# A change to a kernel

A Trainium2 kernel in raw Bass. Each change is traced through the code before it is run; then its result is given, and at the end why.

## The inputs

From the reference program:

~~~python
kernel_name = 'mk_adaln_ffn_d2_seqx_r4_35e4f6'
~~~

The reference program's inputs, by name, type and shape:

~~~text
x: float32 [8, 256, 1024]
itok_B_1_14: int32 [8]
itok_B_1_7: int32 [8]
L0_cond_weight: float32 [16, 1024, 1024]
L0_ffn_gamma: float32 [1024]
L0_ffn_beta: float32 [1024]
L0_ffn_w1: float32 [1024, 1024]
L0_ffn_b1: float32 [1024]
L0_ffn_w3: float32 [1024, 1024]
L0_ffn_b3: float32 [1024]
L1_cond_weight: float32 [1024, 1024]
L1_cond_bias: float32 [1024]
L1_cond_lora_a_weights: float32 [8, 16, 1024]
L1_cond_lora_b_weights: float32 [8, 1024, 16]
L1_cond_scaling_factors: float32 [8]
L1_ffn_W_res: float32 [16, 1024]
L1_ffn_W_pre: float32 [4, 1024]
L1_ffn_W_post: float32 [4, 1024]
L1_ffn_H_res_base: float32 [4, 4]
L1_ffn_H_pre_base: float32 [4]
L1_ffn_H_post_base: float32 [4]
L1_ffn_gate: float32 [1]
L1_ffn_W_branch: float32 [256, 256]
~~~

## The kernel

This version passes the check below. Parts that the changes do not touch are left out, as marked.

~~~python
from contextlib import ExitStack
import concourse.bass as bass
from concourse import mybir
F32 = mybir.dt.float32
F32R = mybir.dt.float32r
BF16 = mybir.dt.bfloat16
I32 = mybir.dt.int32
ALU = mybir.AluOpType
ACT = mybir.ActivationFunctionType
AX = mybir.AxisListType
P = 128
LN_EPS = 1e-5
RMS_EPS = 1.1920929e-07
QMAX = 127.0
Q_FLOOR = 1e-8
ROUND = 1.5 * 2.0 ** 23
INV_TAU = 10.0
SINKHORN = 50
def adaln_ffn(nc, x_tok, x_tr, cond_w, ids_cond, ids_lora, gamma, beta, w1, b1, w3, b3, base_w, base_w_nat,
              lora_a, lora_bt, lora_b_nat, bias_row, bias_col, scaling, head_w, head_base, gate, branch_w, out):
    NB, _, NTOK, D = x_tok.shape
    KC = D // P
    PAIRS = KC // 2
    S = NTOK * P
    NT = NB * NTOK
    H2 = D // 2
    NA, RANK = lora_bt.shape[0], lora_bt.shape[1]
    NS = 4
    C = D // NS
    NH = head_w.shape[2]
    NR = NS * NS
    LO, LZ = 2 * 32, 3 * 32
    VC = 32
    GROUP = NT // 2
    HG = GROUP // 2
    MIX = 4
    HALF = NB // 2
    TQ = P // NS
    SEL_BANK = 4
    BLK = 3
    AHEAD = 4
    x1_dram = nc.dram_tensor("x1_scratch", (NT, P, D), F32).ap()
    y_dram = nc.dram_tensor("y_scratch", (NT, P, D), F32).ap()
    sw_dram = nc.dram_tensor("wscale_scratch", (2, KC, P), F32).ap()
    c_dram = nc.dram_tensor("lorahead_scratch", (NA, RANK, NH), F32).ap()
    cb_dram = nc.dram_tensor("biashead_scratch", (1, NH), F32).ap()
    def wait(eng, sem, n):
        if isinstance(n, int) and n <= 0:
            return
        eng.wait_ge(sem, n)
    with ExitStack() as ctx:
        def sb_in(c, name, shape, dt):
            return c.enter_context(nc.sbuf_tensor(name, shape, dt))
        part_s = ctx.enter_context(ExitStack())
        stage = [sb_in(part_s, f"stage{i}", [P, D], F32) for i in range(2 * KC)]
        ST = len(stage)
        bnat, vsb = stage[ST - 2], stage[ST - 1]
        part_s.close()
        part_w = ctx.enter_context(ExitStack())
        w_hi = [sb_in(part_w, f"w_hi{i}", [P, 2, D], F32R) for i in range(PAIRS)]
        w_lo = [sb_in(part_w, f"w_lo{i}", [P, 2, D], F32R) for i in range(PAIRS)]
        rest = ctx.enter_context(ExitStack())
        def sb(name, shape, dt):
            return sb_in(rest, name, shape, dt)
        def sem(name):
            return ctx.enter_context(nc.semaphore(name))
        PS = ctx.enter_context(nc.psum_tensor("PS", [P, 8, H2], F32))
        T_BANK, O_BANK, LL_BANK, LG_BANK = 4, 6, 6, 7
# ... lines 69 to 74 left out
        y = [sb(f"y{t}", [P, D], F32) for t in range(NTOK)]
        ident = sb("ident", [P, P], F32)
        av_hi = sb("av_hi", [P, KC, P], F32R)
        av_lo = sb("av_lo", [P, KC, P], F32R)
# ... lines 79 to 84 left out
        def sa(name, shape, dt):
            return sb_in(part_a, name, shape, dt)
# ... lines 87 to 133 left out
        mr = [sb(f"mr{i}", [P, NS, C], F32) for i in range(MIX)]
        sel = sb("sel", [P, NS, NS, TQ, NS], F32)
        mask = sb("mask", [P, TQ], F32)
        br = sb("br", [P, NB, NTOK * C], F32)
        post = [sb(f"post{i}", [P, P, NS], F32) for i in range(2)]
        blk = [sb(f"blk{i}", [P, NS, TQ, NS], F32) for i in range(BLK)]
        hs = sb("hs", [P, NS, GROUP, NS], F32)
        rest.close()
        part_w.close()
        ny = [sb_in(ctx, f"ny{i}", [P, NS, C], F32) for i in range(GROUP)]
        nr = [sb_in(ctx, f"nr{i}", [P, NS, C], F32) for i in range(GROUP)]
        vec_ld, bias_ld, ids_ld, ones_set = sem("vec_ld"), sem("bias_ld"), sem("ids_ld"), sem("ones_set")
        id_zero, id_set = sem("id_zero"), sem("id_set")
# ... lines 147 to 151 left out
        c_mm, c_sb, c_st = sem("c_mm"), sem("c_sb"), sem("c_st")
        wld = [sem(f"wld{i}") for i in range(PAIRS)]
        whi_done, wlo_done, l0_pair, l0_evac = sem("whi_done"), sem("wlo_done"), sem("l0_pair"), sem("l0_evac")
        ln_step, ln_sqrt, q1_done, q2_done = sem("ln_step"), sem("ln_sqrt"), sem("q1_done"), sem("q2_done")
        t1_done, e1_done, m1_done, o1_done = sem("t1_done"), sem("e1_done"), sem("m1_done"), sem("o1_done")
        t3_done, e3_done, m3_done, o3_done = sem("t3_done"), sem("e3_done"), sem("m3_done"), sem("o3_done")
        g_pre, g_act, g_step = sem("g_pre"), sem("g_act"), sem("g_step")
        xr_ld, xb3_done, x1_done = sem("xr_ld"), sem("xb3_done"), sem("x1_done")
        x1_st = [sem(f"x1_st{t}") for t in range(NTOK)]
        x1n_ld = [sem(f"x1n_ld{t}") for t in range(NTOK)]
        xt_done, xh_done, xl_done = sem("xt_done"), sem("xh_done"), sem("xl_done")
        a_ld, a_hi, a_lo, e_ld, e_hi, e_lo = sem("a_ld"), sem("a_hi"), sem("a_lo"), sem("e_ld"), sem("e_hi"), sem("e_lo")
        ll_done, f_done, ls_done = sem("ll_done"), sem("f_done"), sem("ls_done")
        l1_done, lg_done, y_ev, ss_done = sem("l1_done"), sem("lg_done"), sem("y_ev"), sem("ss_done")
        hd_step, hd_sqrt, hd_exp, xp_step = sem("hd_step"), sem("hd_sqrt"), sem("hd_exp"), sem("xp_step")
        xpT_done, xph_done, xpl_done, br_done = sem("xpT_done"), sem("xph_done"), sem("xpl_done"), sem("br_done")
        br_ev = sem("br_ev")
        y_st = [sem(f"y_st{t}") for t in range(NTOK)]
        sk_step, sk_exp = sem("sk_step"), sem("sk_exp")
        k_step = [sem(f"k_step{i}") for i in range(2)]
        my_ld = [sem(f"my_ld{i}") for i in range(MIX)]
        o_st = [sem(f"o_st{i}") for i in range(MIX)]
        sel_zero, sel_set, mask_set = sem("sel_zero"), sem("sel_set"), sem("mask_set")
        hs_mm, hs_sb, post_done, blk_done = sem("hs_mm"), sem("hs_sb"), sem("post_done"), sem("blk_done")
        pm_done, pm_ev, nblk_done, fm_done = sem("pm_done"), sem("pm_ev"), sem("nblk_done"), sem("fm_done")
        nx_ld = [sem(f"nx_ld{i}") for i in range(GROUP)]
        ny_ld = [sem(f"ny_ld{i}") for i in range(GROUP)]
        f_add, f_copy = sem("f_add"), sem("f_copy")
        n_st = sem("n_st")
        b_zero = sem("b_zero")
        gate_step, gate_exp = sem("gate_step"), sem("gate_exp")
        block = ctx.enter_context(nc.Block())
        B_LOADS = 7
        NW = 2 * KC
        NST = 3 * KC
        LN_OPS = 13
        G_OPS = 3
        HD_OPS = 14
        K_OPS = 6
        SK_OPS = 12
        B_ITERS = 12
        @block.sync
        def _(sp):
            sp.dma_start(ids[0:1, 0, :], ids_cond).then_inc(ids_ld, 16)
            sp.dma_start(ids[0:1, 1, :], ids_lora).then_inc(ids_ld, 16)
            def load_w(s, pr):
                a = sp.value_load(ids[0:1, 0, bass.ds(s, 1)], min_val=0, max_val=cond_w.shape[0] - 1)
                if s == HALF:
                    sp.wait_ge(wlo_done, pr + 1)
                else:
                    wait(sp, l0_pair, (s - 1) * PAIRS + pr + 1)
                src = cond_w[bass.ds(a, 1), :, 2 * pr:2 * pr + 2, :].rearrange("a p c n -> (a p) c n")
                sp.dma_start(w_raw[pr][:, :, :], src).then_inc(wld[pr], 16)
                xs = x_tr[s:s + 1, :, 2 * pr:2 * pr + 2, :].rearrange("a p c n -> (a p) c n")
                sp.dma_start(x_raw[pr][:, :, :], xs).then_inc(wld[pr], 16)
            def load_base(pr):
                sp.wait_ge(l0_pair, (HALF - 1) * PAIRS + pr + 1)
                sp.dma_start(w_raw[pr][:, :, :], base_w[:, 2 * pr:2 * pr + 2, :]).then_inc(wld[pr], 16)
            def load_stage(m):
                sp.dma_start(stage[m][:, :], (w1, w3)[m // KC][m % KC]).then_inc(st_ld[m], 16)
            def load_nat(c):
                sp.wait_ge(st_T, 2 * (c + 1))
                sp.dma_start(stage[c][:, :], base_w_nat[c]).then_inc(st_ld[c], 16)
            def store_scales(w):
                sp.wait_ge(st_inv, KC * (w + 1))
                with nc.allow_non_contiguous_dma(reason="1024 scales, once"):
                    sp.dma_start(sw_dram[w].rearrange("c p -> p c"), wsc[:, 1, KC * w:KC * (w + 1)]).then_inc(swst, 16)
            def load_scales(w, v):
                sp.wait_ge(swst, 16 * (w + 1))
                sp.dma_start(vecs[:, v, :], sw_dram[w:w + 1].rearrange("w c p -> w (c p)").to_broadcast([P, D])
                             ).then_inc(swld, 16)
            def load_xres(s):
                wait(sp, x1_done, NTOK * s)
                sp.dma_start(xres[:, :, :], x_tok[bass.ds(s, 1), :, :, :].rearrange("a p t n -> (a p) t n")).then_inc(xr_ld, 16)
            def store_x1(s, t):
                sp.wait_ge(x1_done, NTOK * s + t + 1)
                sp.dma_start(x1_dram[bass.ds(NTOK * s + t, 1), :, :].rearrange("a p n -> (a p) n"),
                             x1buf[t][:, :]).then_inc(x1_st[t], 16)
# ... lines 230 to 266 left out
            def step_a(s):
                load_w(s + 1, 0)
                load_w(s + 1, 1)
                store_x1(s - 2, 0)
                load_w(s + 1, 2)
                store_x1(s - 2, 1)
                load_w(s + 1, 3)
                load_xres(s - 1)
# ... lines 275 to 295 left out
            def load_x1n(b, t):
                sp.wait_ge(x1_st[t], b * 16 + 16)
                wait(sp, xt_done, b * 4 + (2 * t - 2))
                sp.dma_start(x1n[t][:, :], x1_dram[bass.ds(NTOK * b + t, 1), :, :].rearrange("a p n -> (a p) n")
                             ).then_inc(x1n_ld[t], 16)
            def load_lora(b):
                a = sp.value_load(ids[0:1, 1, bass.ds(b, 1)], min_val=0, max_val=NA - 1)
                wait(sp, a_lo, b)
                sp.dma_start(a_st[:, :, :], lora_a[bass.ds(a, 1), :, :, :].rearrange("a p c r -> (a p) c r")).then_inc(a_ld, 16)
                wait(sp, e_lo, b)
                for r in (0, 32, 64):
                    sp.dma_start(estage[r:r + RANK, 0:D], lora_bt[bass.ds(a, 1), :, :].rearrange("a r n -> (a r) n")).then_inc(e_ld, 16)
                    sp.dma_start(estage[r:r + RANK, D:D + NH], c_dram[bass.ds(a, 1), :, :].rearrange("a r n -> (a r) n")).then_inc(e_ld, 16)
                    sp.dma_start(e_scale[r:r + RANK, :], scaling[bass.ds(a, 1), :].to_broadcast([RANK, 1])).then_inc(e_ld, 16)
            def store_y(b):
                for t in range(NTOK):
                    sp.wait_ge(xp_step, 8 * b + 7 + t)
                    sp.dma_start(y_dram[bass.ds(NTOK * b + t, 1), :, :].rearrange("a p n -> (a p) n"), y[t][:, :]
                                 ).then_inc(y_st[t], 16)
            def step_b(b, first=False, last=False):
                if not first:
                    store_y(b - 1)
                if not last:
                    for t in range(NTOK):
                        load_x1n(b + 1, t)
                    load_lora(b + 1)
# ... lines 322 to 341 left out
            for b in range(1, NB - 1):
                step_b(b)
            step_b(NB - 1, last=True)
            def streams(a):
                return a.rearrange("(j t) (r c) -> (t r) j c", j=NS, r=NS)
            def load_mix(j):
                i = j % MIX
                sp.dma_start(my[i][:, :, :], streams(y_dram[j])).then_inc(my_ld[i], 16)
                sp.dma_start(mr[i][:, :, :], streams(x1_dram[j])).then_inc(my_ld[i], 16)
            def load_last_x(i):
                sp.dma_start(nr[i][:, :, :], streams(x1_dram[GROUP + i])).then_inc(nx_ld[i], 16)
            def load_last_y(i):
                sp.dma_start(ny[i][:, :, :], streams(y_dram[GROUP + i])).then_inc(ny_ld[i], 16)
            for t in range(NTOK):
                sp.wait_ge(y_st[t], 16 * (NB - 1))
            sp.wait_ge(wlo_done, PAIRS)
            for j in range(MIX):
                load_mix(j)
            sp.wait_ge(l1_done, 4 * NB)
            for i in range(GROUP):
                load_last_x(i)
            store_y(NB - 1)
            for i in range(GROUP - NTOK):
                load_last_y(i)
            for t in range(NTOK):
                sp.wait_ge(y_st[t], 16 * NB)
            for i in range(GROUP - NTOK, GROUP):
                load_last_y(i)
            for j in range(GROUP):
                sp.wait_ge(pm_ev, AHEAD + j + 1)
                sp.dma_start(streams(out[j]), mr[j % MIX][:, :, :]).then_inc(o_st[j % MIX], 16)
                if j + MIX < GROUP:
                    sp.wait_ge(o_st[j % MIX], 16 * (j // MIX + 1))
                    load_mix(j + MIX)
            for i in range(GROUP):
                if i % 2:
                    sp.wait_ge(f_copy, i // 2 + 1)
                else:
                    sp.wait_ge(f_add, i // 2 + 1)
                sp.dma_start(streams(out[GROUP + i]), nr[i][:, :, :]).then_inc(n_st, 16)
            for i in range(MIX):
                sp.wait_ge(o_st[i], GROUP // MIX * 16)
            sp.wait_ge(n_st, 16 * GROUP)
        @block.gpsimd
        def _(pool):
            nc.gpsimd.memset(ident[:, :], 0.0).then_inc(id_zero, 1)
            pool.wait_ge(id_zero, 1)
            nc.gpsimd.affine_select(out=ident[:, :], in_=ident[:, :], compare_op=ALU.not_equal, fill=1.0,
                                    base=0, pattern=[[-1, P]], channel_multiplier=1).then_inc(id_set, 1)
            def split_lo(pr):
                pool.wait_ge(whi_done, pr + 1)
                nc.gpsimd.tensor_tensor(w_lo[pr][:, :, :], w_raw[pr][:, :, :], w_hi[pr][:, :, :],
                                        ALU.subtract).then_inc(wlo_done, 1)
            def add_b3(s):
                pool.wait_ge(xr_ld, 16 * (s + 1))
                for t in range(NTOK):
                    nc.gpsimd.tensor_tensor(xres[:, t, :], xres[:, t, :], vecs[:, V_B3, :], ALU.add).then_inc(xb3_done, 1)
            pool.wait_ge(bias_ld, 16 * 2)
            for s in range(HALF - 2):
                add_b3(s)
            split_lo(0)
            split_lo(1)
            add_b3(HALF - 2)
            split_lo(2)
            split_lo(3)
            for s in range(HALF - 1, NB):
                add_b3(s)
            def lora_lo(b):
                pool.wait_ge(a_hi, b + 1)
                nc.gpsimd.tensor_tensor(av_lo[:, :, 0:RANK], a_st[:, :, :], av_hi[:, :, 0:RANK],
                                        ALU.subtract).then_inc(a_lo, 1)
            lora_lo(0)
            pool.wait_ge(xb3_done, NT)
            pool.wait_ge(o3_done, 2 * NT)
            pool.wait_ge(x1_done, NT)
            nc.gpsimd.memset(sel[:, :, :, :, :], 0.0).then_inc(sel_zero, 1)
            for b in range(1, NB):
                lora_lo(b)
        @block.scalar
        def _(act):
            def split_hi(pr):
                act.wait_ge(wld[pr], 32 * HALF + 16)
                nc.scalar.activation(w_hi[pr][:, :, :], w_raw[pr][:, :, :], ACT.Copy).then_inc(whi_done, 1)
            def evac_stage(m):
                wq = (w1q, w3q)[m // KC]
                for h in range(2):
                    act.wait_ge(st_T, 2 * m + h + 1)
                    nc.scalar.activation(wq[:, 4 * h:4 * h + 4, (m % KC) * P:(m % KC + 1) * P],
                                         PS[:, T_BANK + h, :].rearrange("p (c n) -> p c n", c=4),
                                         ACT.Identity, bias=round_c[:, 1:2]).then_inc(st_ev, 1)
            def evac_l0(s, t):
                act.wait_ge(l0_pair, PAIRS * (s + 1))
                wait(act, t1_done, 4 * (s - 1) + 2 * t + 2)
                nc.scalar.activation(hbuf[t][:, :].rearrange("p (b n) -> p b n", b=2), PS[:, 2 * t:2 * t + 2, :],
                                     ACT.Copy).then_inc(l0_evac, 1)
            def ln_root(s, t):
                j = NTOK * s + t
                act.wait_ge(ln_step, LN_OPS * j + 4)
                nc.scalar.activation(lnst[:, t, 3:4], lnst[:, t, 2:3], ACT.Sqrt).then_inc(ln_sqrt, 1)
            def quant1(s, t):
                act.wait_ge(ln_step, LN_OPS * (NTOK * s + t + 1))
                nc.scalar.activation(hbuf[t][:, :], hbuf[t][:, :], ACT.Identity, bias=round_c[:, 0:1],
                                     scale=lnst[:, t, 9:10]).then_inc(q1_done, 1)
            def gelu(s, t):
                act.wait_ge(g_pre, NTOK * s + t + 1)
                nc.scalar.activation(gbuf[t][:, :], gbuf[t][:, :], ACT.Gelu).then_inc(g_act, 1)
            def quant2(s, t):
                act.wait_ge(g_step, G_OPS * (NTOK * s + t + 1))
                nc.scalar.activation(gbuf[t][:, :], gbuf[t][:, :], ACT.Identity, bias=round_c[:, 0:1],
                                     scale=q2st[:, t, 2:3]).then_inc(q2_done, 1)
            def evac_T(s, t, which):
                done, ev = (t1_done, e1_done) if which == 1 else (t3_done, e3_done)
                if which == 1:
                    wait(act, m3_done, 4 * (s - 1) + 2 * t + 2)
                else:
                    act.wait_ge(m1_done, 4 * s + 2 * t + 2)
# ... lines 458 to 463 left out
            for m in range(KC):
                evac_stage(m)
                if m == 3:
                    for v, src in ((V_GAMMA, gamma), (V_BETA, beta)):
                        act.dma_start(vecs[:, v, :], src.to_broadcast([P, D])).then_inc(vec_ld, 16)
                    act.dma_start(hbase[:, :], head_base.to_broadcast([P, NH])).then_inc(misc_ld, 16)
                    act.dma_start(gate_c[:, 0:1], gate.to_broadcast([P, 1])).then_inc(misc_ld, 16)
            evac_l0(0, 0)
            evac_l0(0, 1)
            for v, src in ((V_B1, b1), (V_B3, b3)):
                act.dma_start(vecs[:, v, :], src.to_broadcast([P, D])).then_inc(bias_ld, 16)
            ln_root(0, 0)
            evac_stage(KC)
# ... lines 477 to 499 left out
            def composites_1():
                act.wait_ge(v_mm, KC)
                nc.scalar.activation(vsb[0:NH, :].rearrange("p (b n) -> p b n", b=2), PS[0:NH, O_BANK:O_BANK + 2, :],
                                     ACT.Copy).then_inc(v_sb, 1)
            def composites_2():
                act.wait_ge(c_mm, 2)
                nc.scalar.activation(csb[:, 0, :], PS[:, O_BANK, 0:NH], ACT.Copy).then_inc(c_sb, 1)
                nc.scalar.activation(csb[0:1, 1, :], PS[0:1, O_BANK, NH:2 * NH], ACT.Copy).then_inc(c_sb, 1)
                act.wait_ge(v_T, 1)
                act.wait_ge(ones_set, 2)
                nc.scalar.activation(av_hi[:, :, VC:VC + NH], PS[:, O_BANK + 1, 0:KC * NH].rearrange("p (c n) -> p c n", c=KC),
                                     ACT.Copy).then_inc(v_hi, 1)
            def evac_xT(b, t):
                for h in range(2):
                    act.wait_ge(xt_done, 4 * b + 2 * t + h + 1)
                    wait(act, l1_done, 4 * (b - 1) + 2 * t + 2)
                    nc.scalar.activation(xT_hi[:, 4 * h:4 * h + 4, t * P:(t + 1) * P],
                                         PS[:, T_BANK + h, :].rearrange("p (c n) -> p c n", c=4), ACT.Copy).then_inc(xh_done, 1)
            def step_a(s):
                if s == 3:
# ... lines 520 to 549 left out
            def lora_hi(b):
                act.wait_ge(a_ld, 16 * (b + 1))
                wait(act, ll_done, b)
                nc.scalar.activation(av_hi[:, :, 0:RANK], a_st[:, :, :], ACT.Copy).then_inc(a_hi, 1)
            def stack_hi(b):
                act.wait_ge(e_ld, 16 * 9 * (b + 1))
                wait(act, l1_done, 4 * b)
                wait(act, lg_done, b)
                nc.scalar.activation(es[0:LZ, :], estage[:, :], ACT.Copy, scale=e_scale[:, 0:1]).then_inc(e_hi, 1)
            def evac_ll(b):
                act.wait_ge(ll_done, b + 1)
                nc.scalar.activation(fbuf[:, :], PS[:, LL_BANK, 0:S], ACT.Copy)
                nc.scalar.activation(ls[0:RANK, :], PS[0:RANK, LL_BANK, 0:S], ACT.Copy)
                nc.scalar.activation(ls[32:32 + RANK, :], PS[0:RANK, LL_BANK, 0:S], ACT.Copy).then_inc(f_done, 1)
            def evac_y(b, t):
                for h in range(2):
                    act.wait_ge(l1_done, 4 * b + 2 * t + h + 1)
                    wait(act, y_st[t], 16 * b)
                    nc.scalar.activation(y[t][:, h * H2:(h + 1) * H2], PS[:, 2 * t + h, :], ACT.Copy).then_inc(y_ev, 1)
            def square(b, t):
                act.wait_ge(y_ev, 4 * b + 2 * t + 2)
                nc.scalar.activation(sq[:, :], y[t][:, :], ACT.Square, accum_out=hd[:, 0, t:t + 1]).then_inc(ss_done, 1)
            def head_root(b):
                act.wait_ge(hd_step, HD_OPS * b + 1)
                nc.scalar.activation(hd[:, 2, :], hd[:, 1, :], ACT.Sqrt).then_inc(hd_sqrt, 1)
            def head_exp(b):
                act.wait_ge(hd_step, HD_OPS * b + 11)
                nc.scalar.activation(hp[:, NTOK * b:NTOK * (b + 1), :, :], sm[:, :, :, :], ACT.Exp).then_inc(hd_exp, 1)
            def evac_branch(b):
                act.wait_ge(br_done, b + 1)
                nc.scalar.activation(br[:, b, :], PS[:, LL_BANK, 0:NTOK * C], ACT.Copy).then_inc(br_ev, 1)
            def selectors():
                act.wait_ge(sel_zero, 1)
                for r in range(NS):
                    ins = nc.scalar.activation(sel[:, r, :, :, r], ident[:, :].rearrange("p (j t) -> p j t", j=NS), ACT.Copy)
                ins.then_inc(sel_set, 1)
            def evac_xp(b):
                act.wait_ge(xpT_done, b + 1)
                wait(act, br_done, b)
                nc.scalar.activation(xpT_hi[:, :, :, :], PS[:, LG_BANK, :].rearrange("p (t c n) -> p t c n", t=NTOK, c=2),
                                     ACT.Copy).then_inc(xph_done, 1)
            evac_T(NB - 2, 0, 3)
            ln_root(NB - 1, 0)
# ... lines 593 to 601 left out
            for t in range(NTOK):
                evac_T(NB - 1, t, 3)
            def step_b(b, first=False, last=False):
                stack_hi(b)
                evac_ll(b)
# ... lines 607 to 621 left out
            act.wait_ge(b_ld, 16 * B_LOADS)
            nc.scalar.activation(wb_hi[:, :, :], wbst[:, :, :], ACT.Copy).then_inc(wb_split, 1)
            lora_hi(0)
            def exponentials(g):
                act.wait_ge(sk_step, SK_OPS * g + 2)
                nc.scalar.activation(hres[g][:, :, :, :], skz[:, :, :, :], ACT.Exp, scale=INV_TAU).then_inc(sk_exp, 1)
                act.wait_ge(sk_step, SK_OPS * g + 3)
                nc.scalar.activation(ska[:, 1], ska[:, 0], ACT.Ln).then_inc(sk_exp, 1)
                act.wait_ge(sk_step, SK_OPS * g + 6)
                nc.scalar.activation(hres[g][:, :, :, :], hres[g][:, :, :, :], ACT.Exp).then_inc(sk_exp, 1)
            step_b(0, first=True)
            selectors()
            for b in range(1, NB // 2):
                step_b(b)
            exponentials(0)
            for b in range(NB // 2, NB - 1):
                step_b(b)
            step_b(NB - 1, last=True)
            def post_block(n, tile):
                wait(act, pm_done, n - 1)
                for q in range(NS):
                    ins = nc.scalar.activation(post[n % 2][:, :, q], ident[:, :], ACT.Copy, scale=hp[:, tile, 1, q:q + 1])
                ins.then_inc(post_done, 1)
            def mix_block(k):
                wait(act, pm_done, AHEAD + k - BLK + 1)
                for j in range(NS):
                    for q in range(NS):
                        ins = nc.scalar.activation(blk[k % BLK][:, j, :, q], mask[:, :], ACT.Copy, scale=hs[:, j, k, q:q + 1])
                ins.then_inc(blk_done, 1)
            def evac_mix(n, to):
                act.wait_ge(pm_done, n + 1)
                b = 2 * (n % 2)
                nc.scalar.activation(to[:, :, :].rearrange("p (b j) c -> p b (j c)", b=2), PS[:, b:b + 2, :],
                                     ACT.Copy).then_inc(pm_ev, 1)
            act.wait_ge(mask_set, 1)
            post_block(0, GROUP)
            evac_xp(NB - 1)
            for n in range(1, AHEAD):
                post_block(n, GROUP + n)
                evac_mix(n - 1, nr[n - 1])
            evac_branch(NB - 1)
            act.wait_ge(sk_step, SK_OPS)
            exponentials(1)
            act.wait_ge(hs_mm, 1)
            nc.scalar.activation(hs[:, :, :, :].rearrange("p j t q -> p (j t q)"), PS[:, SEL_BANK, 0:NS * GROUP * NS],
                                 ACT.Copy).then_inc(hs_sb, 1)
            act.wait_ge(hs_sb, 1)
            for k in range(GROUP):
                post_block(AHEAD + k, k)
                mix_block(k)
                evac_mix(AHEAD + k - 1, nr[AHEAD - 1] if k == 0 else mr[(k - 1) % MIX])
            for i in range(AHEAD, GROUP):
                n = GROUP + i
                post_block(n, GROUP + i)
                evac_mix(n - 1, mr[(GROUP - 1) % MIX] if i == AHEAD else nr[i - 1])
            evac_mix(2 * GROUP - 1, nr[GROUP - 1])
            for i in range(1, GROUP, 2):
                act.wait_ge(fm_done, i + 1)
                b = 2 * (i % 2)
                nc.scalar.activation(nr[i][:, :, :].rearrange("p (b j) c -> p b (j c)", b=2), PS[:, b:b + 2, :],
                                     ACT.Copy).then_inc(f_copy, 1)
        @block.tensor
        def _(pe):
            pe.wait_ge(id_set, 1)
            def l0(s, pr):
                pe.wait_ge(wld[pr], 32 * s + 32 + (16 if s >= HALF else 0))
                if pr == 0:
                    wait(pe, l0_evac, NTOK * s)
                for c in range(2):
                    for t in range(NTOK):
                        for h in range(2):
                            mm = pe.matmul(PS[:, 2 * t + h, :], x_raw[pr][:, c, t * P:(t + 1) * P],
                                           w_raw[pr][:, c, h * H2:(h + 1) * H2],
                                           start=(pr == 0 and c == 0), stop=(pr == PAIRS - 1 and c == 1))
                mm.then_inc(l0_pair, 1)
            def stage_T(m):
                pe.wait_ge(st_q, m + 1)
                for h in range(2):
                    if m == KC + 4:
                        pe.wait_ge(e1_done, h + 1)
                    elif m == KC + 6:
                        pe.wait_ge(e1_done, 2 + h + 1)
                    else:
                        wait(pe, st_ev, 2 * (m - 1) + h + 1)
                    for c in range(4):
                        tr = pe.transpose(PS[:, T_BANK + h, c * P:(c + 1) * P],
                                          stage[m][:, (4 * h + c) * P:(4 * h + c + 1) * P], ident[:, :])
                    tr.then_inc(st_T, 1)
            def t_bank_free(s, t, which, h):
                if which == 1 and s == 0:
                    pe.wait_ge(st_ev, 2 * (KC + 3 + 2 * t) + h + 1)
                elif which == 3 and s == 0 and t == 0:
                    pe.wait_ge(st_ev, 2 * (KC + 7) + h + 1)
                elif which == 3 and s == NB - 2 and t == 0:
                    pe.wait_ge(xl_done, 2 + h + 1)
                elif t == 1:
                    pe.wait_ge(e1_done if which == 1 else e3_done, 4 * s + h + 1)
                elif which == 1:
                    wait(pe, e3_done, 4 * (s - 1) + 2 + h + 1)
                else:
                    pe.wait_ge(e1_done, 4 * s + 2 + h + 1)
            def o_bank_free(s, t, which, h):
                if t == 1:
                    pe.wait_ge(o1_done if which == 1 else o3_done, 4 * s + h + 1)
                elif which == 1:
                    wait(pe, o3_done, 4 * (s - 1) + 2 + h + 1)
                else:
                    pe.wait_ge(o1_done, 4 * s + 2 + h + 1)
            def transposes(s, t, which):
                q, done, src = (q1_done, t1_done, hbuf) if which == 1 else (q2_done, t3_done, gbuf)
                pe.wait_ge(q, NTOK * s + t + 1)
                for h in range(2):
                    t_bank_free(s, t, which, h)
                    for c in range(4):
                        tr = pe.transpose(PS[:, T_BANK + h, c * P:(c + 1) * P],
                                          src[t][:, (4 * h + c) * P:(4 * h + c + 1) * P], ident[:, :])
                    tr.then_inc(done, 1)
            def product(s, t, which):
                ev, done, wq = (e1_done, m1_done, w1q) if which == 1 else (e3_done, m3_done, w3q)
                pe.wait_ge(ev, 4 * s + 2 * t + 2)
                for h in range(2):
                    o_bank_free(s, t, which, h)
                    for c in range(KC):
                        mm = pe.matmul(PS[:, O_BANK + h, :], qT[t][:, c, :], wq[:, c, h * H2:(h + 1) * H2],
                                       start=(c == 0), stop=(c == KC - 1))
                    mm.then_inc(done, 1)
# ... lines 748 to 767 left out
            def composites_1():
                pe.wait_ge(misc_ld, 5 * 16)
                pe.wait_ge(o1_done, 4 * 2)
                for c in range(KC):
                    pe.wait_ge(st_ld[c], 16 * 2)
                    for h in range(2):
                        mm = pe.matmul(PS[0:NH, O_BANK + h, :], w24[:, c, :], stage[c][:, h * H2:(h + 1) * H2],
                                       start=(c == 0), stop=(c == KC - 1))
                    mm.then_inc(v_mm, 1)
# ... lines 777 to 849 left out
            def low_rank(b, t, h):
                pe.wait_ge(ls_done, b + 1)
                pe.wait_ge(e_lo, b + 1)
                pe.matmul(PS[:, 2 * t + h, :], ls[:, t * P:(t + 1) * P], es[:, h * H2:(h + 1) * H2],
                          start=False, stop=True).then_inc(l1_done, 1)
            def heads(b):
                wait(pe, xpl_done, b)
                for t in range(NTOK):
                    pe.matmul(PS[:, LG_BANK, t * NH:(t + 1) * NH], fbuf[:, t * P:(t + 1) * P], ident[:, VC:VC + NH],
                              start=True, stop=False)
                    mm = pe.matmul(PS[:, LG_BANK, t * NH:(t + 1) * NH], ls[:, t * P:(t + 1) * P], es[:, D:D + NH],
                                   start=False, stop=True)
                mm.then_inc(lg_done, 1)
            def branch_transposes(b):
                for t in range(NTOK):
                    pe.wait_ge(xp_step, 8 * b + 7 + t)
                    for c in range(2):
                        tr = pe.transpose(PS[:, LG_BANK, (2 * t + c) * P:(2 * t + c + 1) * P], xp[t][:, c * P:(c + 1) * P],
                                          ident[:, :])
                tr.then_inc(xpT_done, 1)
            def branch(b):
                pe.wait_ge(wb_split, 2)
                pe.wait_ge(xpl_done, b + 1)
                for t in range(NTOK):
                    for c in range(2):
                        for xx, ws in ((xpT_hi, wb_hi), (xpT_hi, wb_lo), (xpT_lo, wb_hi)):
                            mm = pe.matmul(PS[:, LL_BANK, t * C:(t + 1) * C], xx[:, t, c, :], ws[:, c, :],
                                           start=(c == 0 and xx is xpT_hi and ws is wb_hi), stop=(c == 1 and xx is xpT_lo))
                mm.then_inc(br_done, 1)
            def step_b(b, first=False, last=False):
                base(b, 0, 0)
                low_and_heads(b)
# ... lines 882 to 922 left out
            for b in range(1, NB - 1):
                step_b(b)
            step_b(NB - 1, last=True)
            branch_transposes(NB - 1)
            branch(NB - 1)
            def region(n, j):
                b = 2 * (n % 2)
                return PS[:, b + j // 2, (j % 2) * C:(j % 2 + 1) * C]
            def rest_part(n, tile, xs, done):
                if n < 2:
                    pe.wait_ge(y_ev, 4 * NB)
                else:
                    pe.wait_ge(pm_ev, n - 1)
                for h in range(2):
                    pe.matmul(PS[:, 2 * (n % 2) + h, :], ident[:, :], xs[:, 2 * h:2 * h + 2, :].rearrange("p j c -> p (j c)"),
                              start=True, stop=False)
                pe.wait_ge(post_done, n + 1)
                pe.wait_ge(br_ev, tile // NTOK + 1)
                pt = post[n % 2][:, :, :].rearrange("p t q -> p (t q)")
                for j in range(NS):
                    mm = pe.matmul(region(n, j), pt[:, j * P:(j + 1) * P],
                                   br[:, tile // NTOK, (tile % NTOK) * C:(tile % NTOK + 1) * C], start=False, stop=(done and j % 2 == 1))
                if done:
                    mm.then_inc(pm_done, 1)
            def mix_part(n, k):
                pe.wait_ge(blk_done, k + 1)
                for j in range(NS):
                    mm = pe.matmul(region(n, j), blk[k % BLK][:, j, :, :].rearrange("p t q -> p (t q)"), my[k % MIX][:, j, :],
                                   start=False, stop=(j % 2 == 1))
                mm.then_inc(pm_done, 1)
            def select(g):
                pe.wait_ge(sel_set, 1)
                pe.wait_ge(sk_step, SK_OPS * (g + 1))
                if g == 0:
                    pe.wait_ge(xl_done, 4 * NB)
                for j in range(NS):
                    for r in range(NS):
                        mm = pe.matmul(PS[:, SEL_BANK + g, j * GROUP * NS:(j + 1) * GROUP * NS],
                                       sel[:, r, j, :, :].rearrange("p t q -> p (t q)"), hres[g][:, :, :, r],
                                       start=(r == 0), stop=(r == NS - 1))
                mm.then_inc(hs_mm, 1)
            def last(i):
                pe.wait_ge(nblk_done, i + 1)
                pe.wait_ge(ny_ld[i], 16)
                if i < 2:
                    pe.wait_ge(pm_ev, 2 * GROUP)
                elif i % 2:
                    pe.wait_ge(f_copy, i // 2)
                else:
                    pe.wait_ge(f_add, i // 2)
                if i % 2:
                    for h in range(2):
                        pe.matmul(PS[:, 2 * (i % 2) + h, :], ident[:, :],
                                  nr[i][:, 2 * h:2 * h + 2, :].rearrange("p j c -> p (j c)"), start=True, stop=False)
                for j in range(NS):
                    mm = pe.matmul(region(i, j), blk[i % BLK][:, j, :, :].rearrange("p t q -> p (t q)"), ny[i][:, j, :],
                                   start=(i % 2 == 0), stop=(i % 2 == 0 or j % 2 == 1))
                mm.then_inc(fm_done, 1)
            for i in range(AHEAD):
                pe.wait_ge(nx_ld[i], 16)
                rest_part(i, GROUP + i, nr[i], True)
            select(0)
            for k in range(GROUP):
                pe.wait_ge(my_ld[k % MIX], 32 * (k // MIX + 1))
                rest_part(AHEAD + k, k, mr[k % MIX], False)
                mix_part(AHEAD + k, k)
            for i in range(AHEAD, GROUP):
                pe.wait_ge(nx_ld[i], 16)
                rest_part(GROUP + i, GROUP + i, nr[i], True)
            select(1)
            for i in range(GROUP):
                last(i)
        @block.vector
        def _(dve):
            nc.vector.memset(round_c[:, 0:1], ROUND)
            nc.vector.memset(round_c[:, 1:2], -ROUND).then_inc(ones_set, 1)
            nc.vector.memset(av_hi[:, :, :].bitcast(F32), 0.0)
            nc.vector.memset(av_lo[:, :, :].bitcast(F32), 0.0).then_inc(ones_set, 1)
            def quantise_stage(m):
                for u in (m, m + 1):
                    dve.wait_ge(st_ld[u], 16)
                    nc.vector.tensor_reduce(wsc[:, 0, u:u + 1], stage[u][:, :], AX.X, ALU.max,
                                            apply_absolute_value=True).then_inc(st_max, 1)
                for u in (m, m + 1):
                    dve.wait_ge(st_max, 2 * m + 1 + u - m)
# ... lines 1008 to 1016 left out
            def layer_norm(s, t):
# ... lines 1018 to 1041 left out
                dve.wait_ge(ln_step, k + 10)
                nc.vector.tensor_reduce(lnst[:, t, 7:8], h[:, :], AX.X, ALU.max, apply_absolute_value=True).then_inc(ln_step, 1)
                dve.wait_ge(ln_step, k + 11)
                nc.vector.tensor_scalar(lnst[:, t, 8:9], lnst[:, t, 7:8], 1.0 / QMAX, Q_FLOOR,
# ... lines 1046 to 1048 left out
            def finish_w1(s, t):
                j = NTOK * s + t
                g = gbuf[t]
                wait(dve, t3_done, 4 * (s - 1) + 2 * t + 2)
                for h in range(2):
                    dve.wait_ge(m1_done, 2 * j + h + 1)
# ... lines 1055 to 1059 left out
                dve.wait_ge(g_act, j + 1)
                nc.vector.tensor_reduce(q2st[:, t, 0:1], g[:, :], AX.X, ALU.max, apply_absolute_value=True).then_inc(g_step, 1)
                dve.wait_ge(g_step, G_OPS * j + 1)
                nc.vector.tensor_scalar(q2st[:, t, 1:2], q2st[:, t, 0:1], 1.0 / QMAX, Q_FLOOR,
# ... lines 1064 to 1066 left out
            def finish_w3(s, t):
                j = NTOK * s + t
                wait(dve, x1_st[t], 16 * s)
                for h in range(2):
                    dve.wait_ge(m3_done, 2 * j + h + 1)
# ... lines 1072 to 1099 left out
            def composites():
                dve.wait_ge(v_hi, 1)
                nc.vector.tensor_tensor(av_lo[:, :, VC:VC + NH], PS[:, O_BANK + 1, 0:KC * NH].rearrange("p (c n) -> p c n", c=KC),
                                        av_hi[:, :, VC:VC + NH], ALU.subtract).then_inc(v_lo, 1)
            def lo_xT(b, t):
                for h in range(2):
                    dve.wait_ge(xh_done, 4 * b + 2 * t + h + 1)
                    nc.vector.tensor_tensor(xT_lo[:, 4 * h:4 * h + 4, t * P:(t + 1) * P],
                                            PS[:, T_BANK + h, :].rearrange("p (c n) -> p c n", c=4),
                                            xT_hi[:, 4 * h:4 * h + 4, t * P:(t + 1) * P], ALU.subtract).then_inc(xl_done, 1)
# ... lines 1110 to 1125 left out
            def lo_stacks(b):
                dve.wait_ge(e_hi, b + 1)
                nc.vector.scalar_tensor_tensor(out=es[32:64, :], in0=estage[32:64, :], scalar=e_scale[32:64, 0:1],
                                               in1=es[32:64, :], op0=ALU.mult, op1=ALU.subtract).then_inc(e_lo, 1)
                dve.wait_ge(f_done, b + 1)
                nc.vector.tensor_tensor(ls[LO:LO + RANK, :], PS[0:RANK, LL_BANK, 0:S], ls[0:RANK, :],
                                        ALU.subtract).then_inc(ls_done, 1)
            def softmaxes(b):
                k = HD_OPS * b
                n = [0]
                def link(ins):
                    n[0] += 1
                    ins.then_inc(hd_step, 1)
                    dve.wait_ge(hd_step, k + n[0])
                dve.wait_ge(ss_done, NTOK * (b + 1))
# ... lines 1141 to 1159 left out
                nc.vector.tensor_tensor(sm[:, :, :, :], hl, smr[:, 0, :].rearrange("p (t k i) -> p t k i", t=NTOK, i=1)
                                        .to_broadcast([P, NTOK, 2, NS]), ALU.subtract).then_inc(hd_step, 1)
                n[0] += 1
                assert n[0] == 11
# ... lines 1164 to 1170 left out
            def gather(b):
                wait(dve, xpT_done, b)
                for t in range(NTOK):
                    nc.vector.tensor_scalar(xp[t][:, :], y[t][:, 0:C], hp[:, NTOK * b + t, 0, 0:1], None, ALU.mult).then_inc(xp_step, 1)
                for r in range(1, NS):
                    for t in range(NTOK):
                        dve.wait_ge(xp_step, 8 * b + 2 * r + t - 1)
                        nc.vector.scalar_tensor_tensor(out=xp[t][:, :], in0=y[t][:, r * C:(r + 1) * C],
                                                       scalar=hp[:, NTOK * b + t, 0, r:r + 1], in1=xp[t][:, :],
                                                       op0=ALU.mult, op1=ALU.add).then_inc(xp_step, 1)
            def lo_xp(b):
                dve.wait_ge(xph_done, b + 1)
                nc.vector.tensor_tensor(xpT_lo[:, :, :, :], PS[:, LG_BANK, :].rearrange("p (t c n) -> p t c n", t=NTOK, c=2),
                                        xpT_hi[:, :, :, :], ALU.subtract).then_inc(xpl_done, 1)
# ... lines 1185 to 1203 left out
            def rows(v, n):
                return v.rearrange("p t (i o) -> p t i o", o=1).to_broadcast([P, n, NS, NS])
            def cols(v, n):
                return v.rearrange("p t (o j) -> p t o j", o=1).to_broadcast([P, n, NS, NS])
            chain = [slice(i * HG, (i + 1) * HG) for i in range(2)]
            def sk_link(ins, n):
                ins.then_inc(sk_step, 1)
                dve.wait_ge(sk_step, n)
            def sinkhorn_start(g):
# ... lines 1213 to 1249 left out
            def iterations(g, it, n):
                for u in range(n):
                    half(it * K_OPS + (g * K0 + K_OPS * u + 3), True)
                    half(it * K_OPS + (g * K0 + K_OPS * u + 6), False)
            def sinkhorn_finish(g):
                k = SK_OPS * g
                hr = hres[g]
                for i in range(2):
                    dve.wait_ge(k_step[i], g * K0 + K_OPS * (SINKHORN - 1) + 3)
                    nc.vector.tensor_tensor(kprod[i][:, :, :, :], kmat[i][:, :, :, :], cols(kb[i][:, :, :], HG),
                                            ALU.mult).then_inc(k_step[i], 1)
                for i in range(2):
                    dve.wait_ge(k_step[i], (g + 1) * K0)
                    nc.vector.tensor_tensor(hr[:, chain[i], :, :], kprod[i][:, :, :, :], rows(ka[i][:, :, :], HG),
                                            ALU.mult).then_inc(sk_step, 1)
                dve.wait_ge(sk_step, k + 10)
                sk_link(nc.vector.tensor_scalar(hr[:, :, :, :], hr[:, :, :, :], gate_c[:, 2:3], None, ALU.mult), k + 11)
                diag = hr[:, :, :, :].rearrange("p t i j -> p t (i j)")[:, :, 0:NR:NS + 1]
                nc.vector.tensor_scalar(diag, diag, gate_c[:, 3:4], None, ALU.add).then_inc(sk_step, 1)
            def step_b(b, first=False, last=False, sink=False):
                def share(i):
                    if sink:
                        n = B_ITERS // 4
                        iterations(0, (b - NB // 2) * B_ITERS + i * n, n)
                lo_stacks(b)
                if not first:
                    lo_xp(b - 1)
                share(0)
                share(1)
                if not last:
                    lo_xT(b + 1, 0)
                share(2)
                if not last:
                    lo_xT(b + 1, 1)
                softmaxes(b)
                gather(b)
                share(3)
            step_b(0, first=True)
            nc.vector.tensor_reduce(mask[:, :], ident[:, :].rearrange("p (t q) -> p t q", q=NS), AX.X, ALU.max).then_inc(mask_set, 1)
            for b in range(1, NB // 2):
                step_b(b)
            sinkhorn_start(0)
            for b in range(NB // 2, NB - 1):
                step_b(b, sink=True)
            step_b(NB - 1, last=True, sink=True)
            lo_xp(NB - 1)
            iterations(0, NB // 2 * B_ITERS, SINKHORN - 1 - NB // 2 * B_ITERS)
            sinkhorn_finish(0)
            sinkhorn_start(1)
            iterations(1, 0, SINKHORN - 1)
            sinkhorn_finish(1)
            def last_block(i):
                wait(dve, fm_done, i - BLK + 1)
                hv = PS[:, SEL_BANK + 1, 0:NS * GROUP * NS].rearrange("p (j t o q) -> p j t o q", j=NS, t=GROUP, o=1)
                nc.vector.tensor_tensor(blk[i % BLK][:, :, :, :],
                                        mask[:, :].rearrange("p (a t o) -> p a t o", a=1, o=1).to_broadcast([P, NS, TQ, NS]),
                                        hv[:, :, i, :, :].to_broadcast([P, NS, TQ, NS]), ALU.mult).then_inc(nblk_done, 1)
            def last_add(i):
                dve.wait_ge(fm_done, i + 1)
                nc.vector.tensor_tensor(nr[i][:, :, :].rearrange("p (b j) c -> p b (j c)", b=2), PS[:, 0:2, :],
                                        nr[i][:, :, :].rearrange("p (b j) c -> p b (j c)", b=2), ALU.add).then_inc(f_add, 1)
            dve.wait_ge(mask_set, 1)
            dve.wait_ge(hs_mm, 2)
            last_block(0)
            last_block(1)
            for i in range(2, GROUP):
                last_block(i)
                if i % 2 == 0:
                    last_add(i - 2)
            last_add(GROUP - 2)
_OUT = (16, 128, 1024)
def kernel(**inputs):
    import numpy as np
    import concourse.bacc as bacc
    from concourse.bass_utils import run_bass_kernel_spmd
    I = {k: np.asarray(v) for k, v in inputs.items()}
    def blocks(a):
        a = a.reshape(*a.shape[:-2], a.shape[-2] // P, P, a.shape[-1])
        return np.swapaxes(a, -3, -2)
    x = I["x"]
    nb, s, d = x.shape
    heads = np.concatenate([I["L1_ffn_W_res"], I["L1_ffn_W_pre"], I["L1_ffn_W_post"]])
    lora_b = I["L1_cond_lora_b_weights"]
    bias = I["L1_cond_bias"]
    arrays = {
        "x_tok": blocks(x),
        "x_tr": blocks(x.transpose(0, 2, 1)),
        "cond_w": blocks(I["L0_cond_weight"].transpose(0, 2, 1)),
        "ids_cond": I["itok_B_1_14"].reshape(1, nb),
        "ids_lora": I["itok_B_1_7"].reshape(1, nb),
        "gamma": I["L0_ffn_gamma"].reshape(1, d),
        "beta": I["L0_ffn_beta"].reshape(1, d),
        "w1": I["L0_ffn_w1"].reshape(d // P, P, d),
        "b1": I["L0_ffn_b1"].reshape(1, d),
        "w3": I["L0_ffn_w3"].reshape(d // P, P, d),
        "b3": I["L0_ffn_b3"].reshape(1, d),
        "base_w": blocks(I["L1_cond_weight"].T),
        "base_w_nat": I["L1_cond_weight"].reshape(d // P, P, d),
        "lora_a": blocks(I["L1_cond_lora_a_weights"].transpose(0, 2, 1)),
        "lora_bt": lora_b.transpose(0, 2, 1),
        "lora_b_nat": lora_b.reshape(lora_b.shape[0], d // P, P, -1).transpose(2, 1, 0, 3).reshape(P, d),
        "bias_row": bias.reshape(1, d),
        "bias_col": bias.reshape(d // P, P).T,
        "scaling": I["L1_cond_scaling_factors"].reshape(-1, 1),
        "head_w": blocks(heads.T),
        "head_base": np.concatenate([I["L1_ffn_H_res_base"].reshape(1, -1), I["L1_ffn_H_pre_base"].reshape(1, -1),
                                     I["L1_ffn_H_post_base"].reshape(1, -1)], axis=1),
        "gate": I["L1_ffn_gate"].reshape(1, 1),
        "branch_w": blocks(I["L1_ffn_W_branch"]),
    }
    nc = bacc.Bacc("TRN2", target_bir_lowering=False, num_devices=1)
    args = {}
    for name in list(arrays):
        arrays[name] = np.ascontiguousarray(arrays[name])
        args[name] = nc.dram_tensor(f"{name}_dram", arrays[name].shape, mybir.dt.from_np(arrays[name].dtype),
                                    kind="ExternalInput").ap()
    args["out"] = nc.dram_tensor("out_dram", _OUT, F32, kind="ExternalOutput").ap()
    adaln_ffn(nc, **args)
    r = run_bass_kernel_spmd(nc, [{f"{k}_dram": v for k, v in arrays.items()}], core_ids=[0])
    return np.asarray(r.results[0]["out_dram"]).reshape(nb, s, d)
~~~

## The check

Each version is built for the chip and then run in the instruction-level simulator with its race detector on. The run must end, and the outputs must be finite and agree with the reference within bounds. A version can fail by a data race, a semaphore race, a deadlock, NaN or inf, wrong values, a read of memory that it has not written, or a refusal by the build. The simulator fills memory that was never written with NaN and refuses most reads of bytes that still belong to an earlier tile. The race detector takes semaphore waits and drains, with what follows from them, as order. Queue order serves between TensorE's matmuls and transposes, except in the row-tile case below; on another engine it does not order a compute instruction's write after an earlier compute instruction's read, whatever the distance. It also counts as data races, when nothing orders them, two engines on one PSUM bank and 32-partition quadrant, reads included; two matmuls from different row tiles of one tiling mode into one bank and quadrant; and two Pool instructions in which different Q7 cores both read or both write the same 16 partitions, the cores being counted from each operand's start partition. A wait on an engine's compute instruction covers its earlier compute instructions. Most reads of SBUF or PSUM bytes last written under another tensor's name are refused, padding included.

## Change 1, to the kernel above

~~~diff
--- before.py
+++ after.py
@@ -38,6 +38,7 @@
     TQ = P // NS
     SEL_BANK = 4
     BLK = 3
+    BY_ACT = (2, 4, 6)
     AHEAD = 4
     x1_dram = nc.dram_tensor("x1_scratch", (NT, P, D), F32).ap()
     y_dram = nc.dram_tensor("y_scratch", (NT, P, D), F32).ap()
@@ -176,7 +177,7 @@
         pm_done, pm_ev, nblk_done, fm_done = sem("pm_done"), sem("pm_ev"), sem("nblk_done"), sem("fm_done")
         nx_ld = [sem(f"nx_ld{i}") for i in range(GROUP)]
         ny_ld = [sem(f"ny_ld{i}") for i in range(GROUP)]
-        f_add, f_copy = sem("f_add"), sem("f_copy")
+        f_add, ablk_done = sem("f_add"), sem("ablk_done")
         n_st = sem("n_st")
         b_zero = sem("b_zero")
         gate_step, gate_exp = sem("gate_step"), sem("gate_exp")
@@ -374,10 +375,7 @@
                     sp.wait_ge(o_st[j % MIX], 16 * (j // MIX + 1))
                     load_mix(j + MIX)
             for i in range(GROUP):
-                if i % 2:
-                    sp.wait_ge(f_copy, i // 2 + 1)
-                else:
-                    sp.wait_ge(f_add, i // 2 + 1)
+                sp.wait_ge(f_add, i + 1)
                 sp.dma_start(streams(out[GROUP + i]), nr[i][:, :, :]).then_inc(n_st, 16)
             for i in range(MIX):
                 sp.wait_ge(o_st[i], GROUP // MIX * 16)
@@ -675,11 +673,16 @@
                 post_block(n, GROUP + i)
                 evac_mix(n - 1, mr[(GROUP - 1) % MIX] if i == AHEAD else nr[i - 1])
             evac_mix(2 * GROUP - 1, nr[GROUP - 1])
-            for i in range(1, GROUP, 2):
-                act.wait_ge(fm_done, i + 1)
-                b = 2 * (i % 2)
-                nc.scalar.activation(nr[i][:, :, :].rearrange("p (b j) c -> p b (j c)", b=2), PS[:, b:b + 2, :],
-                                     ACT.Copy).then_inc(f_copy, 1)
+            act.wait_ge(hs_mm, 2)
+            nc.scalar.activation(hs[:, :, :, :].rearrange("p j t q -> p (j t q)"), PS[:, SEL_BANK + 1, 0:NS * GROUP * NS],
+                                 ACT.Copy).then_inc(hs_sb, 1)
+            act.wait_ge(hs_sb, 2)
+            for i in BY_ACT:
+                wait(act, fm_done, i - BLK + 1)
+                for j in range(NS):
+                    for q in range(NS):
+                        ins = nc.scalar.activation(blk[i % BLK][:, j, :, q], mask[:, :], ACT.Copy, scale=hs[:, j, i, q:q + 1])
+                ins.then_inc(ablk_done, 1)
         @block.tensor
         def _(pe):
             pe.wait_ge(id_set, 1)
@@ -962,21 +965,18 @@
                                        start=(r == 0), stop=(r == NS - 1))
                 mm.then_inc(hs_mm, 1)
             def last(i):
-                pe.wait_ge(nblk_done, i + 1)
+                if i in BY_ACT:
+                    pe.wait_ge(ablk_done, BY_ACT.index(i) + 1)
+                else:
+                    pe.wait_ge(nblk_done, i + 1 - sum(a < i for a in BY_ACT))
                 pe.wait_ge(ny_ld[i], 16)
                 if i < 2:
                     pe.wait_ge(pm_ev, 2 * GROUP)
-                elif i % 2:
-                    pe.wait_ge(f_copy, i // 2)
                 else:
-                    pe.wait_ge(f_add, i // 2)
-                if i % 2:
-                    for h in range(2):
-                        pe.matmul(PS[:, 2 * (i % 2) + h, :], ident[:, :],
-                                  nr[i][:, 2 * h:2 * h + 2, :].rearrange("p j c -> p (j c)"), start=True, stop=False)
+                    pe.wait_ge(f_add, i - 1)
                 for j in range(NS):
                     mm = pe.matmul(region(i, j), blk[i % BLK][:, j, :, :].rearrange("p t q -> p (t q)"), ny[i][:, j, :],
-                                   start=(i % 2 == 0), stop=(i % 2 == 0 or j % 2 == 1))
+                                   start=True, stop=True)
                 mm.then_inc(fm_done, 1)
             for i in range(AHEAD):
                 pe.wait_ge(nx_ld[i], 16)
@@ -1300,23 +1300,22 @@
             sinkhorn_finish(1)
             def last_block(i):
                 wait(dve, fm_done, i - BLK + 1)
-                hv = PS[:, SEL_BANK + 1, 0:NS * GROUP * NS].rearrange("p (j t o q) -> p j t o q", j=NS, t=GROUP, o=1)
                 nc.vector.tensor_tensor(blk[i % BLK][:, :, :, :],
                                         mask[:, :].rearrange("p (a t o) -> p a t o", a=1, o=1).to_broadcast([P, NS, TQ, NS]),
-                                        hv[:, :, i, :, :].to_broadcast([P, NS, TQ, NS]), ALU.mult).then_inc(nblk_done, 1)
+                                        hs[:, :, i, :].rearrange("p j (o q) -> p j o q", o=1).to_broadcast([P, NS, TQ, NS]), ALU.mult).then_inc(nblk_done, 1)
             def last_add(i):
                 dve.wait_ge(fm_done, i + 1)
-                nc.vector.tensor_tensor(nr[i][:, :, :].rearrange("p (b j) c -> p b (j c)", b=2), PS[:, 0:2, :],
+                nc.vector.tensor_tensor(nr[i][:, :, :].rearrange("p (b j) c -> p b (j c)", b=2),
+                                        PS[:, 2 * (i % 2):2 * (i % 2) + 2, :],
                                         nr[i][:, :, :].rearrange("p (b j) c -> p b (j c)", b=2), ALU.add).then_inc(f_add, 1)
             dve.wait_ge(mask_set, 1)
-            dve.wait_ge(hs_mm, 2)
+            dve.wait_ge(hs_sb, 2)
             last_block(0)
             last_block(1)
-            for i in range(2, GROUP):
-                last_block(i)
-                if i % 2 == 0:
-                    last_add(i - 2)
-            last_add(GROUP - 2)
+            for i in range(GROUP):
+                if i + 2 < GROUP and i + 2 not in BY_ACT:
+                    last_block(i + 2)
+                last_add(i)
 _OUT = (16, 128, 1024)
 def kernel(**inputs):
     import numpy as np
~~~

### Trace

1. The diff, in order.
 - `BY_ACT = (2, 4, 6)` is a new Python tuple.
 - Semaphore `f_copy` goes and `ablk_done` comes.
 - sync: each final store of `nr[i]` waits `f_add >= i + 1`.
 - scalar: the odd evacuations go. New are a copy of PSUM bank 5 into `hs`, waits `hs_mm` 2 and `hs_sb` 2, and blocks 2, 4, 6 written into `blk[i % 3]`.
 - tensor: `last(i)` picks `ablk_done` or `nblk_done`, waits `f_add >= i - 1`, loses the identity matmuls, and uses start=True, stop=True.
 - vector: `last_block` reads `hs` instead of bank 5. `last_add` takes banks by parity and runs for every i. The gate becomes `hs_sb` 2.

2. Constants: `_OUT` gives NT = 16 tiles and D = 1024. With KC = 8, NH fixed by the heads and GROUP = NT // 2 = 8, C = 256, TQ = 32 and NS = 4. `hs` is [128, 4, 8, 4], 128 fp32 per partition. No SBUF tensor is added or enlarged, so placement stays.

3. Does the second write of `hs` overtake earlier reads of it? `mix_block(k)` reads `scale=hs[:, j, k, q:q + 1]` for k = 0..7 on the same engine, and queue order does not settle a write after a read here. Its last activation increments `blk_done`. PE does `pe.wait_ge(blk_done, k + 1)` in `mix_part`, so block 7 is read only at `blk_done` 8. PE then reaches `pm_done` 16 and `select(1)`, whose last matmul brings `hs_mm` to 2. The scalar queue waits `hs_mm` 2 before the copy. The chain read, `blk_done`, PE, `hs_mm`, write is complete.

4. Bank 5 as a source: `select(1)` writes `PS[:, SEL_BANK + g, ...]` with g = 1, columns 0..127. The copy reads exactly `0:NS * GROUP * NS` = 0..127 after `hs_mm` 2. After `select(1)`, PE touches only banks 0..3 through `region`, and vector reads only banks 0..3 in `last_add`. No other engine can meet scalar on bank 5. The Trainium skill's PSUM page makes the bank and quadrant the unit of collision, so these simultaneous accesses are separate.

5. Layout of `hs`: each j has 32 columns filled from `hres[g][:, :, :, r]`, ordered tile then q. The old view was "(j t o q)"; `hs` flattens as "p j t q". `hs[:, :, i, :]` is [128, 4, 4], split to [128, 4, 1, 4] and broadcast to [128, 4, 32, 4]. That equals the old operand element for element. Scalar computes `mask * hs` with the same indices through the form used in `mix_block`.

6. Operand legality of the new multiply: `mask` and `hs` both lie in SBUF and start at partition 0. The vector-engine page warns about two SBUF inputs starting in different quadrants; these start in the same one. The output is fp32 SBUF.

7. Who has read `hs` written under that name before vector uses it? Scalar's copy increments `hs_sb` from 1 to 2, and vector waits 2. Only those two copies increment it, both in scalar order, with the first confirmed by `act.wait_ge(hs_sb, 1)` long before. Scalar waits 2 before using `hs` as scale, so a stale scale read is excluded.

8. Block slots, with writer, gate and previous reader:
 - 0: vector, slot 0. The previous reader was mix k = 6.
 - 1: vector, slot 1. The previous reader was mix k = 7. Both are covered, since `hs_sb` 2 follows `hs_mm` 2, which follows all mix matmuls.
 - 2: scalar, slot 2, gate 0, so no wait. The previous reader was mix k = 5, covered by scalar's `hs_mm` 2.
 - 3: vector, slot 0, `fm_done` 1, after last(0).
 - 4: scalar, slot 1, `fm_done` 2, after last(1).
 - 5: vector, slot 2, `fm_done` 3, after last(2), which itself waited `ablk_done` 1.
 - 6: scalar, slot 0, `fm_done` 4, after last(3).
 - 7: vector, slot 1, `fm_done` 5, after last(4).
 Cross-engine overwrites are ordered too, because PE waited for the earlier writer before incrementing `fm_done`.

9. Counts in `last`: `nblk_done` is asked for 1, 2, 3, 4, 5 at i = 0, 1, 3, 5, 7 (`i + 1 - sum(a < i ...)` gives 4-1, 6-2, 8-3). Vector issues blocks 0, 1, then 3, 5, 7 at loop trips 1, 3, 5, for five increments. `ablk_done` is asked for 1, 2, 3 and scalar gives three. Each semaphore has a single incrementing engine, and the increment sits on the last of 16 activations, covering the earlier ones.

10. Output banks: i = 0 uses banks 0 and 1, i = 1 uses banks 2 and 3. Both wait `pm_ev` 16, so evacuation 15 of banks 2 and 3 is over. i = 2 waits `f_add` 1, meaning add 0 has read banks 0 and 1. i = 3 waits 2, i = 7 waits 6, meaning add 5. Each matches the bank's last reader. While vector reads one pair, PE writes the other.

11. Can start=True on both column halves lose anything? j = 0 and j = 1 share a bank. The second start clears written bits, not data, as the PSUM page states. Nothing accumulates afterwards, so the first half survives. Without the identity matmuls, odd banks hold only the mixing product and the addend comes from `nr[i]` in `last_add`, giving the same sum.

12. Contents and order of `nr[i]`: the scalar evacuations put rest parts into nr[0..3] and nr[4..7], the last at `pm_ev` 16. Vector's `fm_done` wait follows PE's `pm_ev` 16 wait. The earlier PE reads in `rest_part` precede `pm_done` and hence the evacuation. The store waits `f_add` i + 1, which is add i exactly. The removed `f_copy` has no remaining printed wait.

13. Circular waits? Start: `select(1)`, copy to `hs`, blocks 0 and 1, last(0), add 0. Then vector trip 1 makes block 3 on `fm_done` 1 and add 1 on `fm_done` 2. last(2) needs block 2 (ungated) and `f_add` 1. Middle: block 5 needs `fm_done` 3, already needed by add 2 before it; last(4) needs block 4 on `fm_done` 2 and `f_add` 3. End: block 7 needs `fm_done` 5, last(7) needs `f_add` 6, and add 7 follows. Every request points backward. Scalar reaches the copy after `pm_done` 16, which does not depend on any new step. The left-out lines (among them `half` and `sinkhorn_start`) are untouched by the diff and run before this tail.

14. Weighing: no fault is found. The riskiest new access is the second overwrite of `hs` while `mix_block` reads might be outstanding; `act.wait_ge(hs_mm, 2)`, through PE's `blk_done` waits, closes it. The forecast is that the version will pass.

Verdict before the run: it passes the check (chance of passing: 95 in 100).

### Result

The version passed the check.

## Why change 1 passed

A near version failed with a data race:

~~~text
PsumBankConflict: PSUM bank conflict (core 0): Activation READ(PS) and the earlier DVE READ(PS) both use PSUM bank 5, partitions 0-31, and nothing orders them: the earlier instruction is DVE instruction #1899 and engine Activation is only synchronized with DVE instructions through #1897.
Prior Instruction I-9375 : DVE TensorTensor out=[dt.float32@blk1_set:[[512, 128], [1, 512]]] in=[dt.float32@mask_set:[[32, 128], [0, 4], [1, 32], [0, 4]], dt.float32@PS_set+2564:[[4096, 128], [32, 4], [0, 32], [1, 4]]] op=AluOpType.mult  update:S[nblk_done]++1
[cut]
~~~

From that version to this one:

~~~diff
--- before.py
+++ after.py
@@ -38,5 +38,5 @@
     TQ = P // NS
     SEL_BANK = 4
-    BLK = 4
+    BLK = 3
     BY_ACT = (2, 4, 6)
     AHEAD = 4
@@ -1301,8 +1301,7 @@
             def last_block(i):
                 wait(dve, fm_done, i - BLK + 1)
-                hv = PS[:, SEL_BANK + 1, 0:NS * GROUP * NS].rearrange("p (j t o q) -> p j t o q", j=NS, t=GROUP, o=1)
                 nc.vector.tensor_tensor(blk[i % BLK][:, :, :, :],
                                         mask[:, :].rearrange("p (a t o) -> p a t o", a=1, o=1).to_broadcast([P, NS, TQ, NS]),
-                                        hv[:, :, i, :, :].to_broadcast([P, NS, TQ, NS]), ALU.mult).then_inc(nblk_done, 1)
+                                        hs[:, :, i, :].rearrange("p j (o q) -> p j o q", o=1).to_broadcast([P, NS, TQ, NS]), ALU.mult).then_inc(nblk_done, 1)
             def last_add(i):
                 dve.wait_ge(fm_done, i + 1)
@@ -1311,5 +1310,5 @@
                                         nr[i][:, :, :].rearrange("p (b j) c -> p b (j c)", b=2), ALU.add).then_inc(f_add, 1)
             dve.wait_ge(mask_set, 1)
-            dve.wait_ge(hs_mm, 2)
+            dve.wait_ge(hs_sb, 2)
             last_block(0)
             last_block(1)
~~~

The easiest break was PSUM bank 5, `PS[:, SEL_BANK + 1, ...]`. After `select(1)` raises `hs_mm` to 2, scalar copies that bank into `hs`. The near version released vector on `dve.wait_ge(hs_mm, 2)` as well, and its `last_block` read the same bank through `hv`.

The message names DVE #1899. Its output is blk1 and its input is `PS_set+2564`. That is 5 × 512 + 4, so it is `last_block(1)`. The operands of the later Activation READ(PS) are cut from the message, but it is the `hs` copy: once `hs_mm` is 2, scalar reads bank 5 nowhere else.

The rule comes from the check and the PSUM page: two engines on one bank and 32-partition quadrant conflict, reads included. The page reports `PSUM_COLLISION` and wrong read data on trn2, for a ScalarE read against a VectorE read too; these two instructions themselves were not run on a chip.

Here `last_block` reads `hs[:, :, i, :]` in SBUF, and `dve.wait_ge(hs_sb, 2)` holds vector until the copy is complete. Scalar is then the only reader of bank 5 in this tail, and vector cannot see the old `hs`. The old kernel also read bank 5 from vector, but its scalar tail read only banks 2 and 3, so nothing met it there.

`last_add` and PE share banks 0 to 3; `fm_done` and `pe.wait_ge(f_add, i - 1)` order them.

The trace in hindsight. The forecast was right. Steps 4 and 7 decided it: step 4 leaves scalar as the only reader of bank 5, and step 7 ties vector's `hs` reads to `hs_sb` 2. Recounted: the `nblk_done` targets are 1 to 5 at i = 0, 1, 3, 5, 7; `ablk_done` reaches 3; last(7) waits `f_add` 6. Step 14 ranks the `hs` overwrite as riskiest, while the near version's run shows the bank 5 read as the place that broke. The pass settles, for the checker only, the slot rotation with `BLK = 3`, the alternating banks and the absence of a hang. Step 13 takes the left-out `half` and `sinkhorn_start` as finishing before the tail.

To carry over. When a change adds a second engine's copy out of a PSUM bank, check that every other engine's read of that bank is moved to the copy or ordered against it, and that a read moved to the copy waits for the copy, not only for the matmul.
